# A change to a kernel

A Trainium2 kernel in raw Bass. Each change is traced through the code before it is run; then its result is given, and at the end why.

## The inputs

From the reference program:

~~~python
kernel_name = 'mk_flamingo_gated_d4_seqx_r8_3ce2c0'
~~~

The reference program's inputs, by name, type and shape:

~~~text
x: float32 [16, 128, 256]
fside_S2_0: float32 [128]
ctx_2048: float32 [16, 128, 256]
mask_BxS2_ik0: int32 [16, 128]
mask_BxSxS2_ff0: float32 [16, 128, 128]
g_xattn: float32 [4]
g_ffn: float32 [4]
L0_xattn_k: float32 [16, 256]
L0_ffn_gate_w: float32 [256, 32]
L0_ffn_w_gate: float32 [32, 256, 96]
L0_ffn_w_up: float32 [32, 256, 96]
L0_ffn_w_down: float32 [32, 96, 256]
L1_xattn_Wq: float32 [256, 256]
L1_xattn_bq: float32 [256]
L1_xattn_Wk: float32 [256, 256]
L1_xattn_bk: float32 [256]
L1_xattn_Wv: float32 [256, 256]
L1_xattn_bv: float32 [256]
L1_xattn_Wo: float32 [256, 256]
L1_xattn_bo: float32 [256]
L1_xattn_ln_gamma: float32 [256]
L1_xattn_ln_beta: float32 [256]
L1_xattn_residual_scale: float32 []
L1_ffn_W_gate: float32 [16, 256]
L1_ffn_W_qkv: float32 [768, 256]
L2_xattn_wq: float32 [256, 2048]
L2_xattn_wk: float32 [256, 512]
L2_xattn_wv: float32 [256, 512]
L2_xattn_wo: float32 [2048, 256]
L2_xattn_wk_ctx: float32 [256, 512]
L2_xattn_wv_ctx: float32 [256, 512]
L2_xattn_q_norm_w: float32 [128]
L2_xattn_k_norm_w: float32 [128]
L2_ffn_gate_w: float32 [1024, 256]
L2_ffn_gate_b: float32 [1024]
L2_ffn_val_w: float32 [1024, 256]
L2_ffn_val_b: float32 [1024]
L2_ffn_out_w: float32 [256, 1024]
L2_ffn_out_b: float32 [256]
L3_xattn_wq: float32 [256, 256]
L3_xattn_bq: float32 [256]
L3_xattn_wk: float32 [256, 256]
L3_xattn_bk: float32 [256]
L3_xattn_wv: float32 [256, 256]
L3_xattn_bv: float32 [256]
L3_xattn_wo: float32 [256, 256]
L3_xattn_bo: float32 [256]
L3_ffn_w12: float32 [8, 256, 256]
L3_ffn_w3: float32 [8, 256, 128]
L3_ffn_router_w: float32 [8, 256]
L3_ffn_expert_bias: float32 [8]
L3_ffn_sw1: float32 [1024, 256]
L3_ffn_sw2: float32 [1024, 256]
L3_ffn_sw3: float32 [256, 1024]
~~~

## The kernel

This version passes the check below. Parts that the changes do not touch are left out, as marked.

~~~python
from contextlib import ExitStack
import concourse.bass as bass
import numpy as np
from concourse import mybir
ALU = mybir.AluOpType
ACT = mybir.ActivationFunctionType
AX = mybir.AxisListType
F32 = mybir.dt.float32
BF16 = mybir.dt.bfloat16
I32 = mybir.dt.int32
U16 = mybir.dt.uint16
B, P, C = 16, 128, 256
KC = C // P
NH, HD = 16, 16
# ... lines 15 to 22 left out
class Chain:
# ... lines 24 to 28 left out
    def __call__(self, ins):
        self.n += 1
        ins.then_inc(self.sem, 1)
# ... lines 32 to 58 left out
def after(eng, sem, v):
    if not (isinstance(v, int) and v <= 0):
        eng.wait_ge(sem, v)
class Phase:
    def __init__(self, nc, name):
        self.nc, self.name, self.ctx, self.sems = nc, name, ExitStack(), []
# ... lines 65 to 75 left out
    def sb(self, name, shape, dt=F32):
        return self.ctx.enter_context(self.nc.sbuf_tensor(f"{self.name}_{name}", shape, dt))
    def ps(self, name, dt=F32):
        cols = 512 if dt == F32 else 1024
        return self.ctx.enter_context(self.nc.psum_tensor(f"{self.name}_{name}", [P, cols], dt))
    def block(self):
        return self.ctx.enter_context(self.nc.Block())
class Norm:
    def __init__(self, ph, G, ps):
        self.G, self.ps = G, ps
        self.stat_steps, self.stats_ready, self.rstd_steps, self.xn_ready, self.xT_ps, self.xT_ready = (
            ph.sem(n) for n in ("stat_steps", "stats_ready", "rstd_steps", "xn_ready", "xT_ps", "xT_ready"))
# ... lines 88 to 105 left out
    def normalise(self, dve, b, p):
        dve.wait_ge(self.rstd_steps, 2 * b + 2)
        if self.ps is not None:
            after(dve, self.xT_ps, b - 1)
        dve.tensor_scalar(self.xn[p][:], self.G["x_all"][:, b, :], self.mv[p][:, 0:1], self.rstd[p][:, 0:1],
                          ALU.subtract, ALU.mult).then_inc(self.xn_ready, 1)
# ... lines 112 to 121 left out
    def scalar(self, act, b, p):
        act.wait_ge(self.xT_ps, b + 1)
        act.activation(self.xT[p][:].rearrange("p k t -> p (k t)"), self.ps[:, 0:C],
                       ACT.Copy).then_inc(self.xT_ready, 1)
# ... lines 126 to 149 left out
def phase_hyena(nc, D, G):
    HG, HI = 16, 8
    with Phase(nc, "hyena") as ph:
# ... lines 153 to 157 left out
        with Phase(nc, "hyA") as pa:
# ... lines 159 to 161 left out
            ctx = [pa.sb(f"ctx{i}", [P, C]) for i in range(2)]
# ... lines 163 to 167 left out
            const_in, gmat_ready, m1_ready, skip_ps, evac, added = (
                pa.sem(n) for n in ("const_in", "gmat_ready", "m1_ready", "skip_ps", "evac", "added"))
# ... lines 170 to 172 left out
            def _(sp):
                sp.dma_start(blockones[:], D["c_blockones"]).then_inc(const_in, 16)
                sp.dma_start(biascol[:], D["fside_S2_0"].rearrange("(p a) -> p a", a=1)).then_inc(const_in, 16)
                for p in range(2):
                    sp.dma_start(ctx[p][:], D["ctx_2048"][p]).then_inc(ctx_in[p], 16)
# ... lines 178 to 180 left out
                with sp.Fori(0, B // 2 - 1) as i:
                    for p in range(2):
                        sp.wait_ge(added, 2 * i + p + 1)
                        sp.wait_ge(nm.xT_ps, 2 * i + p + 1)
                        sp.dma_start(ctx[p][:], D["ctx_2048"][2 * i + 2 + p]).then_inc(ctx_in[p], 16)
# ... lines 186 to 191 left out
            def _(dve):
                dve.wait_ge(const_in, 32)
                dve.tensor_scalar(gmat[:], blockones[:], biascol[:, 0:1], None, ALU.mult).then_inc(gmat_ready, 1)
                def body(b, p):
# ... lines 196 to 198 left out
                    dve.tensor_tensor(m1[p][:], xn[p][:], ctx[p][:], ALU.mult).then_inc(m1_ready, 1)
                    dve.wait_ge(skip_ps, b + 1)
                    dve.tensor_tensor(skip[p][:], pD[:, p * C:(p + 1) * C], ctx[p][:], ALU.mult).then_inc(added, 1)
                    dve.wait_ge(added, b + 1)
# ... lines 203 to 325 left out
        with Phase(nc, "hyC") as pc:
            slot = [pc.sb(f"slot{i}", [P, KC, P]) for i in range(2)]
            pB = [pc.ps(f"pB{i}") for i in range(2)]
            copied, back_ps, added = (pc.sem(n) for n in ("copied", "back_ps", "added"))
            block = pc.block()
            @block.scalar
            def _(act):
                def turn(i, p, first):
# ... lines 334 to 336 left out
                    act.activation(slot[p][:], aT[:, :, bass.ds(b * P, P)], ACT.Copy).then_inc(copied, 1)
# ... lines 338 to 343 left out
            def _(pe):
                def turn(i, p, first):
                    b = 2 * i + p
                    pe.wait_ge(copied, b + 1)
                    if not first:
                        pe.wait_ge(added, b - 1)
# ... lines 350 to 358 left out
            def _(dve):
                with dve.Fori(0, B // 2) as i:
                    for p in range(2):
                        b = 2 * i + p
                        dve.wait_ge(back_ps, b + 1)
                        dve.scalar_tensor_tensor(x_all[:, b, :], pB[p][:, 0:C], tg[:, 0:1], x_all[:, b, :],
                                                 ALU.mult, ALU.add).then_inc(added, 1)
class LaneSums:
# ... lines 367 to 369 left out
        self.D, self.G = D, G
# ... lines 371 to 390 left out
    def finish(self, dve):
        dve.wait_ge(self.summed, B + 1)
        dve.tensor_copy(self.G["lane_sums"][0:self.ROWS, :], self.part[0][:, 0:1])
# ... lines 394 to 397 left out
        self.G, self.ps = G, ps
# ... lines 399 to 431 left out
def gated_mlp(nc, G, name, gate, w_gate, w_up, w_down, hidden, chunk, weights, loaded, lanes=None):
# ... lines 433 to 435 left out
    with Phase(nc, name) as ph:
# ... lines 437 to 445 left out
        (xT_ready, gu_ps, silu_done, hid_done, hidw_done, hT_ps, hT_ready, down_done, out_ps, added) = (
            ph.sem(n) for n in ("xT_ready", "gu_ps", "silu_done", "hid_done", "hidw_done", "hT_ps", "hT_ready",
# ... lines 448 to 464 left out
        def _(pool):
            def copy(b, p):
                pool.tensor_copy(xT[p][:], G["xnT"][:, :, bass.ds(b * P, P)]).then_inc(xT_ready, 1)
# ... lines 468 to 484 left out
        def _(pe):
            for s in loaded:
                pe.wait_ge(*s)
            def up(b, p, c, q, old):
                if c == 0:
                    pe.wait_ge(xT_ready, b + 1)
# ... lines 491 to 508 left out
            def down(b, p, c, q):
                pe.wait_ge(hT_ready, q + 1)
                if c == 0 and not (isinstance(b, int) and b < 2):
                    pe.wait_ge(added, b - 1)
# ... lines 513 to 528 left out
        def _(act):
# ... lines 530 to 536 left out
            def evacuate(c, q, old):
                act.wait_ge(hT_ps, q + 1)
                if old:
                    act.wait_ge(down_done, q - 1)
                act.activation(hT[c % 2][:].rearrange("p k t -> p (k t)"), pT[c % 2][:, 0:chunk],
                               ACT.Copy).then_inc(hT_ready, 1)
# ... lines 543 to 545 left out
        def _(dve):
            def finish(b, p):
                dve.wait_ge(down_done, b * NC + NC)
                x = G["x_all"][:, b, :]
                dve.scalar_tensor_tensor(x, pO[p][:, 0:C], G["tg"][:, gate:gate + 1], x,
                                         ALU.mult, ALU.add).then_inc(added, 1)
# ... lines 552 to 572 left out
def phase_gating0(nc, D, G):
    NE, TOPK = 32, 8
    CAP = 2 * (B * P * TOPK // NE)
    with Phase(nc, "gate0") as ph:
        pT, pL, pR = ph.ps("pT"), ph.ps("pL"), ph.ps("pR")
        nm = Norm(ph, G, pT)
        probs, replaced = ph.sb("probs", [P, B, NE]), ph.sb("replaced", [P, B, NE])
        mask, maskb = ph.sb("mask", [P, B, NE]), ph.sb("maskb", [P, B, NE], BF16)
        before, beforeb = ph.sb("before", [P, B, NE]), ph.sb("beforeb", [P, B, NE], BF16)
        top = ph.sb("top", [P, B, 8])
        red, rec = ph.sb("red", [P, B]), ph.sb("rec", [P, B])
        lower = ph.sb("lower", [P, P], BF16)
        onesb = ph.sb("onesb", [P, P], BF16)
        const_in, logits, steps, exp_done, masks, ranks = (
            ph.sem(n) for n in ("const_in", "logits", "steps", "exp_done", "masks", "ranks"))
# ... lines 588 to 597 left out
        def _(pe):
            pe.wait_ge(*G["loaded"]["small"])
            pe.wait_ge(const_in, 32)
            def turn(b, p):
                pe.wait_ge(nm.xT_ready, b + 1)
# ... lines 603 to 612 left out
        def _(act):
# ... lines 614 to 626 left out
            act.activation(probs[:], probs[:], ACT.Exp).then_inc(exp_done, 1)
        @block.vector
        def _(dve):
# ... lines 630 to 636 left out
            dve.wait_ge(exp_done, 1)
# ... lines 638 to 659 left out
    def __init__(self, ph, G, ps_q, ps_k, k_tiles=4):
        self.G, self.ps_q, self.ps_k, self.kt = G, ps_q, ps_k, k_tiles
# ... lines 662 to 686 left out
        last = pe.matmul(out, lhsT=xT[:, k, :], rhs=w[:, k, cols], start=(k == 0), stop=(k == KC - 1))
    return last
def phase_l1_attention(nc, D, G):
    W = G["W"]
    with Phase(nc, "l1x") as ph:
        pT, pQK, pV, pTq, pTk = (ph.ps(n) for n in ("pT", "pQK", "pV", "pTq", "pTk"))
        pS = [ph.ps("pS0"), ph.ps("pS1")]
        pO = ph.ps("pO")
        nm = Norm(ph, G, pT)
# ... lines 696 to 700 left out
        den, rec = ph.sb("den", [P, NH]), ph.sb("rec", [P, NH])
# ... lines 702 to 710 left out
        (mask_in, consts, cT_ready, qkv_ps, v_ready, sc_ps, clipped, exp_done, pv_done, den_steps, att_ready,
         attT_ps, attT_ready, out_ps, delta_ready, stats1, stats2, rstd2, zed_ready, tail_pool) = (
            ph.sem(n) for n in ("mask_in", "consts", "cT_ready", "qkv_ps", "v_ready", "sc_ps", "clipped", "exp_done",
# ... lines 714 to 745 left out
        def _(pe):
# ... lines 747 to 750 left out
            def qkv(b, p):
                pe.wait_ge(nm.xT_ready, b + 1)
# ... lines 753 to 767 left out
            def values(b, p, s):
                pe.wait_ge(exp_done, 4 * b + s + 1)
                if s == 0:
                    after(pe, att_ready, b)
                for m in range(4):
                    h = 4 * m + s
                    last = pe.matmul(pO[:, h * (HD + 1):(h + 1) * (HD + 1)], lhsT=ex[s % 2][:, m, :],
                                     rhs=v[p][:, h, :], start=True, stop=True)
                last.then_inc(pv_done, 1)
            def turn_out(b, p):
                pe.wait_ge(att_ready, b + 1)
                pe.wait_ge(nm.xT_ready, min(b + 3, B) if isinstance(b, int) else b + 3)
# ... lines 780 to 782 left out
            def out(b, p):
                pe.wait_ge(attT_ready, b + 1)
                pe.wait_ge(v_ready, min(b + 3, B) if isinstance(b, int) else b + 3)
                project(pe, pV[:, C:2 * C], attT, W["L1_xattn_Wo"]).then_inc(out_ps, 1)
# ... lines 787 to 792 left out
        def _(act):
            def exp(b, p, s):
                act.wait_ge(clipped, 4 * b + s + 1)
                after(act, pv_done, 4 * b + s - 1)
                act.activation(ex[s % 2][:].rearrange("p m t -> p (m t)"), sc[s % 2][:],
                               ACT.Exp).then_inc(exp_done, 1)
# ... lines 799 to 809 left out
        def _(dve):
# ... lines 811 to 840 left out
            def divide(b, p):
                o = pO[:, 0:NH * (HD + 1)].rearrange("p (h d) -> p h d", h=NH)
                dve.wait_ge(pv_done, 4 * b + 4)
                dve.tensor_scalar(den[:], o[:, :, HD:HD + 1].rearrange("p h d -> p (h d)"), 1.0 + 1e-8, None,
                                  ALU.mult).then_inc(den_steps, 1)
                dve.wait_ge(den_steps, 2 * b + 1)
                dve.reciprocal(rec[:], den[:]).then_inc(den_steps, 1)
                dve.wait_ge(den_steps, 2 * b + 2)
                after(dve, attT_ps, b)
                dve.tensor_tensor(heads(att[:]), o[:, :, 0:HD], bc(rec[:], HD), ALU.mult).then_inc(att_ready, 1)
            def out(b, p):
                dve.wait_ge(out_ps, b + 1)
# ... lines 853 to 869 left out
class HeadSoftmax:
    def __init__(self, ph, G, tq, pS, pP, pO, mask_id, mask_of, v_of, k_of):
        self.G, self.tq, self.pS, self.pP, self.pO = G, tq, pS, pP, pO
        self.mask_id, self.mask_of, self.v_of, self.k_of = mask_id, mask_of, v_of, k_of
        self.sc_ps, self.max_ready, self.exp_done, self.pT_ps, self.pT_ready, self.pv_done, self.norm_steps, self.normalised = (
            ph.sem(n) for n in ("sc_ps", "max_ready", "exp_done", "pT_ps", "pT_ready", "pv_done", "norm_steps",
                                "normalised"))
        self.negmax = [ph.sb(f"negmax{i}", [P, 4]) for i in range(2)]
        self.ex = [ph.sb(f"ex{i}", [P, 4, P]) for i in range(2)]
        self.exT = [ph.sb(f"exT{i}", [P, 4, P]) for i in range(2)]
        self.sums = [ph.sb(f"sums{i}", [P, 4, 4]) for i in range(2)]
        self.rec = ph.sb("rec", [P, NH])
# ... lines 882 to 892 left out
    def turn(self, pe, b, p, s):
        pe.wait_ge(self.exp_done, 4 * b + s + 1)
# ... lines 895 to 897 left out
        last.then_inc(self.pT_ps, 1)
    def values(self, pe, b, p, s):
        pe.wait_ge(self.pT_ready, 4 * b + s + 1)
        if s == 0:
            after(pe, self.normalised, b)
        for m in range(4):
            h = 4 * m + s
            last = pe.matmul(self.pO[:, h * HD:(h + 1) * HD], lhsT=self.exT[s % 2][:, m, :], rhs=self.v_of(p, h),
                             start=True, stop=True)
        last.then_inc(self.pv_done, 1)
# ... lines 908 to 914 left out
    def exp(self, act, b, p, s):
# ... lines 916 to 919 left out
        for m in range(4):
            ins = act.activation(self.ex[s % 2][:, m, :], self.pS[s % 2][:, m * P:(m + 1) * P], ACT.Exp,
                                 bias=self.negmax[s % 2][:, m:m + 1], accum_out=self.sums[p][:, m, s:s + 1])
        ins.then_inc(self.exp_done, 1)
# ... lines 924 to 930 left out
    def evacuate(self, dve, b, p, s):
        dve.wait_ge(self.pT_ps, 4 * b + s + 1)
        after(dve, self.pv_done, 4 * b + s - 1)
        dve.tensor_copy(self.exT[s % 2][:].rearrange("p m t -> p (m t)"), self.pP[:]).then_inc(self.pT_ready, 1)
# ... lines 935 to 940 left out
    def normalise(self, dve, out, b, p):
        dve.wait_ge(self.exp_done, 4 * b + 4)
        dve.reciprocal(self.rec[:], self.sums[p][:].rearrange("p m s -> p (m s)")).then_inc(self.norm_steps, 1)
        dve.wait_ge(self.pv_done, 4 * b + 4)
        dve.wait_ge(self.norm_steps, b + 1)
        dve.tensor_tensor(heads(out), heads(self.pO[:, 0:C]), bc(self.rec[:], HD),
                          ALU.mult).then_inc(self.normalised, 1)
def phase_l1_ffn(nc, D, G):
    W = G["W"]
    with Phase(nc, "l1f") as ph:
        pT, pQK, pV, pTq = (ph.ps(n) for n in ("pT", "pQK", "pV", "pTq"))
        pS = [ph.ps("pS0"), ph.ps("pS1")]
        pP, pO = ph.ps("pP"), ph.ps("pO")
        nm = Norm(ph, G, pT)
# ... lines 955 to 963 left out
        const_in, qkv_ps, gate_neg, gate_exp, steps, qkv_read, added = (
            ph.sem(n) for n in ("const_in", "qkv_ps", "gate_neg", "gate_exp", "steps", "qkv_read", "added"))
# ... lines 966 to 980 left out
        def _(pe):
# ... lines 982 to 989 left out
            def qkv(b, p):
                pe.wait_ge(nm.xT_ready, b + 1)
# ... lines 992 to 996 left out
        def _(act):
            def gate(b, p):
                act.wait_ge(gate_neg, b + 1)
                act.activation(g[:], pV[:, C:C + NH], ACT.Exp, bias=one[:, 0:1],
                               accum_out=total[:, 0:1]).then_inc(gate_exp, 1)
# ... lines 1002 to 1004 left out
        def _(dve):
# ... lines 1006 to 1036 left out
            def divide(b, p):
                sm.normalise(dve, att[:], b, p)
                dve.wait_ge(sm.normalised, b + 1)
                x = G["x_all"][:, b, :]
                dve.scalar_tensor_tensor(x, att[:], G["tg"][:, 5:6], x, ALU.mult, ALU.add).then_inc(added, 1)
            pipeline(dve, order, {"stats": lambda b, p: nm.vector(dve, b, p),
                                  "normalise": lambda b, p: nm.normalise(dve, b, p), "qkv": gate, "pick": pick,
                                  "rows": rows, "divide": divide,
                                  "ternary": lambda b, p: ternary.vector(dve, b, p), **sm.vector_steps(dve)})
def phase_l3_attention(nc, D, G):
    W = G["W"]
    with Phase(nc, "l3x") as ph:
        pT, pQK, pO, pTq, pTk = (ph.ps(n) for n in ("pT", "pQK", "pO", "pTq", "pTk"))
        pS = [ph.ps("pS0"), ph.ps("pS1")]
        pP = ph.ps("pP")
        nm = Norm(ph, G, None)
# ... lines 1053 to 1055 left out
        mask = [ph.sb(f"mask{i}", [P, P]) for i in range(2)]
        qwT = {n: ph.sb(f"w{n}T", [P, KC, C], BF16) for n in "qo"}
        sw = {n: ph.sb(f"sw{n}", [P, C]) for n in "qo"}
        bias = {n: ph.sb(f"b{n}", [P, C]) for n in "qo"}
# ... lines 1060 to 1069 left out
        (wsteps, w_ps, w_read, cT_ready, xq_ps, xqT_ready, kv_read, qkv_ps, q_steps, aq_ps, aqT_ready,
         out_ps, out_read, out_steps, added) = (
            ph.sem(n) for n in ("wsteps", "w_ps", "w_read", "cT_ready", "xq_ps", "xqT_ready", "kv_read", "qkv_ps",
                                "q_steps", "aq_ps", "aqT_ready", "out_ps", "out_read", "out_steps", "added"))
        mask_in = [ph.sem(f"mask_in{i}") for i in range(2)]
        sm = HeadSoftmax(ph, G, tq, pS, pP, pO, G["ident"],
                         lambda p: mask[p][:].unsqueeze(1).to_broadcast([P, 4, P]),
                         lambda p, h: v[p][:, h * HD:(h + 1) * HD], lambda p, m: tq.kT[p][:, m, :])
        order = (("stats", 0), ("xq", 1), ("S1", 2), ("P0", 2), ("quantA", 3), ("normalise", 0), ("S2", 2), ("P1", 2),
                 ("aq", 3), ("V0", 2), ("quantX", 0), ("qkv", 1), ("S3", 2), ("P2", 2), ("rows", 1), ("V1", 2),
                 ("P3", 2), ("turn", 1), ("out", 3), ("V2", 2), ("S0", 1), ("V3", 2), ("divide", 2))
        block = ph.block()
        @block.sync
        def _(sp):
            for p in range(2):
                sp.dma_start(mask[p][:], D["mask_BxSxS2_ff0"][p]).then_inc(mask_in[p], 16)
            with sp.Fori(0, B // 2 - 1) as i:
                for p in range(2):
                    sp.wait_ge(sm.sc_ps, 4 * (2 * i + p + 1))
                    sp.dma_start(mask[p][:], D["mask_BxSxS2_ff0"][2 * i + 2 + p]).then_inc(mask_in[p], 16)
        @block.gpsimd
        def _(pool):
            def stats(b, p):
                nm.pool(pool, b, p)
                if not (isinstance(b, int) and b < 2):
# ... lines 1095 to 1098 left out
        def _(pe):
            for j, n in enumerate("qo"):
                pe.wait_ge(wsteps, 12 * j + 10)
                for ko in range(KC):
                    for ki in range(KC):
                        last = pe.transpose(pTb[:, (2 * ko + ki) * P:(2 * ko + ki + 1) * P],
                                            wq8[:, ko, ki * P:(ki + 1) * P], G["identb"][:])
                last.then_inc(w_ps, 1)
                for ko in range(KC):
                    pe.wait_ge(wsteps, 12 * j + 11 + ko)
                    pe.matmul(pQK[:, ko * P:(ko + 1) * P], lhsT=scale_cols[:], rhs=G["ident"][:], start=True,
                              stop=True).then_inc(w_ps, 1)
                pe.wait_ge(w_read, 2 * j + 2)
            def latest(b):
                return min(b + 3, B) if isinstance(b, int) else b + 3
            def turn_x(b, p):
# ... lines 1115 to 1117 left out
                for k in range(KC):
                    last = pe.transpose(pTb[:, k * P:(k + 1) * P], qx.q[:, k * P:(k + 1) * P], G["identb"][:])
                last.then_inc(xq_ps, 1)
            def turn_a(b, p):
# ... lines 1122 to 1124 left out
                for k in range(KC):
                    last = pe.transpose(pTb[:, C + k * P:C + (k + 1) * P], qa.q[:, k * P:(k + 1) * P], G["identb"][:])
# ... lines 1127 to 1135 left out
            def out(b, p):
                pe.wait_ge(aqT_ready, b + 1)
                pe.wait_ge(kv_read, latest(b))
                project(pe, pT[:, C:2 * C], aqT, qwT["o"]).then_inc(out_ps, 1)
# ... lines 1140 to 1145 left out
        def _(act):
# ... lines 1147 to 1150 left out
            def turn_a(b, p):
                act.wait_ge(aq_ps, b + 1)
                after(act, out_ps, b)
# ... lines 1154 to 1157 left out
        def _(dve):
# ... lines 1159 to 1161 left out
            for j, n in enumerate("qo"):
# ... lines 1163 to 1166 left out
                ch(dve.reciprocal(winv[:], wamax[:]))
# ... lines 1168 to 1180 left out
                dve.tensor_scalar(bias[n][:], W[f"L3_b{n}"][:, 0, :], {"q": 0.25, "o": 1.0}[n], None, ALU.mult)
# ... lines 1182 to 1187 left out
            def rows(b, p):
# ... lines 1189 to 1194 left out
                if not (isinstance(b, int) and b < 2):
# ... lines 1196 to 1198 left out
                dve.tensor_tensor(tq.q[:, :, 0:HD], heads(qpre[:]), heads(bias["q"][:]), ALU.add
                                  ).then_inc(tq.rows_ready, 1)
            def out(b, p):
                dve.wait_ge(out_ps, b + 1)
# ... lines 1203 to 1206 left out
                dve.tensor_tensor(outp[:], outp[:], bias["o"][:], ALU.add).then_inc(out_steps, 1)
                dve.wait_ge(out_steps, 2 * b + 2)
                x = G["x_all"][:, b, :]
                dve.scalar_tensor_tensor(x, outp[:], G["tg"][:, 3:4], x, ALU.mult, ALU.add).then_inc(added, 1)
            pipeline(dve, order, {**sm.vector_steps(dve), "stats": lambda b, p: nm.vector(dve, b, p),
                                  "normalise": lambda b, p: nm.normalise(dve, b, p), "quantX": quant_x,
                                  "quantA": quant_a, "rows": rows,
                                  "out": out, "divide": lambda b, p: sm.normalise(dve, att[:], b, p)})
class Quant:
    def __init__(self, ph, G, name, n, floor, peak_floor=None):
        self.G, self.floor, self.peak_floor = G, floor, peak_floor
# ... lines 1218 to 1222 left out
    def rounded(self, dve, b, x, x_ready, x_count=1, p=0):
# ... lines 1224 to 1233 left out
        dve.reciprocal(self.inv[:], step[:]).then_inc(self.steps, 1)
# ... lines 1235 to 1240 left out
def phase_l2_attention(nc, D, G):
    W, x_all = G["W"], G["x_all"]
    D4 = 4 * P
    with Phase(nc, "l2x") as ph:
        pT, pQ, pTq, pOT = (ph.ps(n) for n in ("pT", "pQ", "pTq", "pOT"))
        pS, pP = [ph.ps("pS0"), ph.ps("pS1")], [ph.ps("pP0"), ph.ps("pP1")]
        nm = Norm(ph, G, pT)
# ... lines 1248 to 1251 left out
        cos_q, sin_q, cos_k, sin_k = (ph.sb(n, [P, P]) for n in ("cos_q", "sin_q", "cos_k", "sin_k"))
        cos, sin, wrow = ph.sb("cos", [P, P]), ph.sb("sin", [P, P]), ph.sb("wrow", [P, 2, P])
        mask = ph.sb("mask", [P, 2, 2, P], BF16)
        square = [ph.sb(f"square{i}", [P, 4, P]) for i in range(2)]
        ssq = [ph.sb(f"ssq{i}", [P, 4]) for i in range(2)]
        rms_q = [ph.sb(f"rms_q{i}", [P, 4]) for i in range(4)]
        rms_k = [ph.sb(f"rms_k{i}", [P, 4]) for i in range(2)]
# ... lines 1259 to 1268 stand in the diff
                 "rec_ready", "prob_ready", "pT_ps", "pT_read_a", "pT_read_v", "ot_ps", "ot_read", "out_ps", "added")
        S = {n: ph.sem(n) for n in names}
        spare = G["spare"]
        block = ph.block()
        def run(eng, prepare0, slot, finish):
            prepare0()
            for g in range(4):
                slot(0, 0, g, False)
            with eng.Fori(0, B // 2 - 1) as i:
                for g in range(4):
                    slot(2 * i + 1, 1, g, False)
                for g in range(4):
                    slot(2 * i + 2, 0, g, False)
            for g in range(4):
                slot(B - 1, 1, g, True)
            finish()
        @block.sync
        def _(sp):
            for dst, src in ((cos[:], D["c_cos"]), (sin[:], D["c_sin"]), (mask[:].bitcast(U16), D["c_mask2"]),
                             (wrow[:, 0, :], D["L2_q_norm"].partition_broadcast(P)),
# ... lines 1289 to 1294 stand in the diff
            if u == 1:
                return W["l2_wkc"], slice(None)
            return W["l2_wq"], slice((u - 2) * D4, (u - 1) * D4)
        @block.tensor
        def _(pe):
            pe.wait_ge(*G["loaded"]["l2"])
            pe.wait_ge(S["const_in"], 96)
            def proj(b, p, u):
                U = 6 * b + u
                after(pe, S["sq_done"], U)
                after(pe, S["mul_done"], U)
                if u == 0:
                    pe.wait_ge(nm.xT_ready, b + 1)
                    pe.wait_ge(cT_sem, b + 1)
                w, cols = unit_w(u)
                project(pe, pQ[:], cT[p] if u == 1 else nm.xT[p], w, cols).then_inc(S["proj_ps"], 1)
            cT_sem = S["cT_ready"]
            def trans(b, p, u):
                U = 6 * b + u
                if u < 2:
                    pe.wait_ge(S["krows_ready"], 2 * b + u + 1)
                    src = krows
                else:
                    pe.wait_ge(S["add_done"], 5 * b + u)
                    src = rows[u % 2]
                after(pe, S["turn_read"], U)
                for h in range(4):
                    last = pe.transpose(pTq[:, h * P:(h + 1) * P], src[:, h, :], G["ident"][:])
                last.then_inc(S["turned"], 1)
# ... lines 1324 to 1411 stand in the diff
            def squares(b, p, u):
                act.wait_ge(S["proj_ps"], 6 * b + u + 1)
                for h in range(4):
                    ins = act.activation(square[u % 2][:, h, :], pQ[:, h * P:(h + 1) * P], ACT.Square,
                                         accum_out=ssq[u % 2][:, h:h + 1])
                ins.then_inc(S["sq_done"], 1)
            def evacuate(b, p, u):
                act.wait_ge(S["turned"], 6 * b + u + 1)
                t = pTq[:].rearrange("p (h k) -> p h k", h=4)
                dst = qT[u % 2][:] if u >= 2 else kT[p][:, :, 1 - u, :]
                act.activation(dst, t, ACT.Copy).then_inc(S["turn_read"], 1)
# ... lines 1423 to 1477 stand in the diff
                U = 6 * b + u
                r = rms_k[u] if u < 2 else rms_q[u - 2]
                pool.wait_ge(S["sq_done"], U + 1)
                pool.tensor_tensor(r[:], ssq[u % 2][:], eps128[:], ALU.add).then_inc(S["rms_steps"], 1)
                pool.wait_ge(S["rms_steps"], 2 * U + 1)
                pool.tensor_tensor(r[:], r[:], G["minus_half"][:, 0:4], ALU.pow).then_inc(S["rms_steps"], 1)
                if u != 1:
                    pool.wait_ge(S["mul_done"], U + 1)
                    pool.tensor_tensor(rows[u % 2][:], part[u % 2][0][:], part[u % 2][1][:],
                                       ALU.add).then_inc(S["add_done"], 1)
            def ctx(b, p):
                pool.tensor_copy(cT[p][:], G["ctxT"][:, :, bass.ds(b * P, P)]).then_inc(S["cT_ready"], 1)
            def prepare0():
                ctx(0, 0)
                nm.pool(pool, 0, 0)
                for u in range(4):
                    unit(0, 0, u)
            def slot(b, p, g, last):
                if g == 0 and not last:
                    nm.pool(pool, b + 1, 1 - p)
# ... lines 1498 to 1508 stand in the diff
            dve.wait_ge(S["const_in"], 96)
            H = P // 2
            for j, (c, s) in enumerate(((cos_q, sin_q), (cos_k, sin_k))):
                dve.tensor_tensor(c[:], cos[:], wrow[:, j, :], ALU.mult)
                dve.tensor_tensor(s[:, 0:H], sin[:, 0:H], wrow[:, j, H:P], ALU.mult)
                dve.tensor_tensor(s[:, H:P], sin[:, H:P], wrow[:, j, 0:H], ALU.mult).then_inc(S["tables"], 1)
            dve.wait_ge(S["tables"], 2)
            def wide(t):
                return t.unsqueeze(1).to_broadcast([P, 4, t.shape[1]])
            def mul(b, p, u):
                U = 6 * b + u
                q = pQ[:].rearrange("p (h d) -> p h d", h=4)
                dve.wait_ge(S["sq_done"], U + 1)
                if u == 1:
                    dve.tensor_tensor(part[1][0][:], q, wide(wrow[:, 1, :]), ALU.mult).then_inc(S["mul_done"], 1)
                    return
                c, s = (cos_k, sin_k) if u == 0 else (cos_q, sin_q)
                a, r = part[u % 2]
                dve.tensor_tensor(a[:], q, wide(c[:]), ALU.mult)
                dve.tensor_tensor(r[:, :, 0:H], q[:, :, H:P], wide(s[:, 0:H]), ALU.mult)
                dve.tensor_tensor(r[:, :, H:P], q[:, :, 0:H], wide(s[:, H:P]), ALU.mult).then_inc(S["mul_done"], 1)
            def key_norm(b, p, u):
                if u == 0:
                    dve.wait_ge(S["add_done"], 5 * b + 1)
                    src = rows[0]
                else:
                    dve.wait_ge(S["rms_steps"], 2 * (6 * b + u) + 2)
                    dve.wait_ge(S["mul_done"], 6 * b + u + 1)
                    src = part[1][0]
                after(dve, S["turned"], 6 * b + (u if u else -4))
                dve.scalar_tensor_tensor(krows[:], src[:], float(np.sqrt(P)), bc(rms_k[u][:], P), ALU.mult,
                                         ALU.mult).then_inc(S["krows_ready"], 1)
            def maxima(b, g):
                N = 4 * b + g
                for j in range(2):
                    c = slice(2 * j, 2 * j + 2)
                    dve.wait_ge(S["sc_ps"], 2 * N + j + 1)
                    dve.tensor_reduce(negmax[:, c], pS[j][:].rearrange("p (h k) -> p h k", h=2), AX.X, ALU.max,
                                      negate=True).then_inc(S["max_steps"], 1)
                    dve.wait_ge(S["max_steps"], 2 * N + j + 1)
                    dve.tensor_tensor(nb[:, c], negmax[:, c], rms_q[g][:, c], ALU.mult).then_inc(S["nb_ready"], 1)
            def divide(b, g):
                N = 4 * b + g
# ... lines 1552 to 1602 stand in the diff
    HT = HID // P
    with Phase(nc, "l2f") as ph:
        pX, pH = ph.ps("pX", BF16), ph.ps("pH", BF16)
        pG = [ph.ps(f"pG{i}") for i in range(2)]
        pV = [ph.ps(f"pV{i}") for i in range(2)]
        pO = [ph.ps(f"pO{i}") for i in range(2)]
        nm = Norm(ph, G, None)
# ... lines 1610 to 1613 left out
        scale = [ph.sb(f"scale{i}", [P, 1]) for i in range(2)]
        step = [ph.sb(f"step{i}", [P, 2]) for i in range(2)]
        gate, val, hid = ph.sb("gate", [P, HID]), ph.sb("val", [P, HID]), ph.sb("hid", [P, HID])
        (const_in, bias_ready, xq_ps, xqT_ready, gv_ps, scaled, gate_ready, silu_done, val_ready, hid_done,
         hq_ps, hqT_ready, out_ps, out_scale, x_ready, added) = (
            ph.sem(n) for n in ("const_in", "bias_ready", "xq_ps", "xqT_ready", "gv_ps", "scaled", "gate_ready",
                                "silu_done", "val_ready", "hid_done", "hq_ps", "hqT_ready", "out_ps", "out_scale",
                                "x_ready", "added"))
        order = (("stats", 0), ("xq", 1), ("GV0", 1), ("hq", 2), ("normalise", 0), ("GV1", 1), ("quantX", 0),
# ... lines 1623 to 1635 left out
        def _(pe):
            def turn_x(b, p):
                pe.wait_ge(qx.ready, b + 1)
                after(pe, xqT_ready, b)
                for k in range(KC):
                    last = pe.transpose(pX[:, k * P:(k + 1) * P], qx.q[:, k * P:(k + 1) * P], G["identb"][:])
# ... lines 1642 to 1648 left out
            def turn_h(b, p):
                pe.wait_ge(qh.ready, b + 1)
                after(pe, hqT_ready, b)
                for t in range(HT):
                    last = pe.transpose(pH[:, t * P:(t + 1) * P], qh.q[:, t * P:(t + 1) * P], G["identb"][:])
                last.then_inc(hq_ps, 1)
            def out(b, p):
                pe.wait_ge(hqT_ready, b + 1)
                after(pe, added, b - 1)
# ... lines 1658 to 1660 left out
                last.then_inc(out_ps, 1)
# ... lines 1662 to 1664 left out
        def _(act):
            def turn_x(b, p):
                act.wait_ge(xq_ps, b + 1)
                if not (isinstance(b, int) and b < 2):
# ... lines 1669 to 1673 left out
            def turn_h(b, p):
                act.wait_ge(hq_ps, b + 1)
                after(act, out_ps, b)
                act.activation(hqT[:].rearrange("p k t -> p (k t)"), pH[:], ACT.Copy).then_inc(hqT_ready, 1)
            def quant_h(b, p):
                act.wait_ge(qh.steps, 4 * b + 4)
                after(act, hq_ps, b)
                act.activation(qh.q[:], qh.y[:], ACT.Copy, bias=-ROUND).then_inc(qh.ready, 1)
# ... lines 1682 to 1684 left out
        def _(dve):
# ... lines 1686 to 1708 left out
            def quant_h(b, p):
                after(dve, qh.ready, b)
                qh.rounded(dve, b, hid[:], hid_done, 2, p)
                dve.tensor_scalar(scale[p][:], qh.step[p][:], gam[:, 2:3], G["tg"][:, 6:7], ALU.mult,
                                  ALU.mult).then_inc(out_scale, 1)
            def add(b, p):
# ... lines 1715 to 1718 left out
                dve.wait_ge(out_ps, b + 1)
                dve.scalar_tensor_tensor(x, pO[p][:, 0:C], scale[p][:, 0:1], x, ALU.mult, ALU.add).then_inc(added, 1)
            pipeline(dve, order, {"stats": lambda b, p: nm.vector(dve, b, p),
                                  "normalise": lambda b, p: nm.normalise(dve, b, p),
# ... lines 1723 to 1726 left out
def phase_gating3(nc, D, G):
    NE = 8
    with Phase(nc, "gate3") as ph:
        pT, pL = ph.ps("pT"), ph.ps("pL")
        nm = Norm(ph, G, pT)
        bias = ph.sb("bias", [P, NE])
        score, pick = ph.sb("score", [P, B, NE]), ph.sb("pick", [P, B, NE])
        top, replaced = ph.sb("top", [P, B, 8]), ph.sb("replaced", [P, B, NE])
        red, rec = ph.sb("red", [P, B]), ph.sb("rec", [P, B])
        const_in, logits, steps, exp_done = (ph.sem(n) for n in ("const_in", "logits", "steps", "exp_done"))
# ... lines 1737 to 1742 left out
        def _(sp):
            sp.dma_start(bias[:], D["L3_expert_bias"].partition_broadcast(P)).then_inc(const_in, 16)
        @block.tensor
        def _(pe):
            def body(b, p):
                pe.wait_ge(nm.xT_ready, b + 1)
# ... lines 1749 to 1751 left out
        def _(act):
# ... lines 1753 to 1765 left out
            act.activation(score[:].rearrange("p b e -> p (b e)"), pL[:, 0:B * NE], ACT.Exp,
                           scale=-1.0).then_inc(exp_done, 1)
        @block.vector
        def _(dve):
# ... lines 1770 to 1772 left out
            dve.wait_ge(exp_done, 1)
            dve.wait_ge(const_in, 16)
            ch(dve.tensor_scalar(score[:], score[:], 1.0, None, ALU.add))
            ch(dve.reciprocal(score[:], score[:]))
            ch(dve.tensor_tensor(pick[:], score[:], bias[:].unsqueeze(1).to_broadcast([P, B, NE]), ALU.add))
# ... lines 1778 to 1786 left out
            ch(dve.reciprocal(rec[:], red[:]))
            dve.tensor_tensor(G["w_all"][:], score[:], bc(rec[:], NE), ALU.mult)
def program(nc, D, out):
    with ExitStack() as top:
        def sb(name, shape, dt=F32):
            return top.enter_context(nc.sbuf_tensor(name, shape, dt))
        G = {}
        G["x_all"] = sb("x_all", [P, B, C])
        G["ctxT"] = sb("ctxT", [P, KC, B * P])
        G["ident"], G["identb"] = sb("ident", [P, P]), sb("identb", [P, P], BF16)
# ... lines 1797 to 1963 left out
~~~

## The check

Each version is built for the chip and then run in the instruction-level simulator with its race detector on. The run must end, and the outputs must be finite and agree with the reference within bounds. A version can fail by a data race, a semaphore race, a deadlock, NaN or inf, wrong values, a read of memory that it has not written, or a refusal by the build. The simulator fills memory that was never written with NaN and refuses most reads of bytes that still belong to an earlier tile.

## Change 1, to the kernel above

~~~diff
--- before.py
+++ after.py
@@ -1259,10 +1259,11 @@
         part = [[ph.sb(f"part{i}{j}", [P, 4, P]) for j in range(2)] for i in range(2)]
         rows = [ph.sb(f"rows{i}", [P, 4, P]) for i in range(2)]
         krows = ph.sb("krows", [P, 4, P])
-        prob = ph.sb("prob", [P, 4, 2 * P])
+        prob = [ph.sb(f"prob{i}", [P, 4, 2 * P]) for i in range(2)]
         probT = ph.sb("probT", [P, 2, 4, P])
         oT = ph.sb("oT", [P, 4, P])
-        negmax, nb, sums, rec = (ph.sb(n, [P, 4]) for n in ("negmax", "nb", "sums", "rec"))
+        negmax, nb, rec = (ph.sb(n, [P, 4]) for n in ("negmax", "nb", "rec"))
+        sums = [ph.sb(f"sums{i}", [P, 4]) for i in range(2)]
         eps128 = ph.sb("eps128", [P, 4])
         names = ("const_in", "tables", "cT_ready", "proj_ps", "sq_done", "mul_done", "rms_steps", "add_done",
                  "krows_ready", "turned", "turn_read", "v_ps", "v_read", "sc_ps", "max_steps", "nb_ready", "exp_done",
@@ -1289,6 +1290,10 @@
                              (wrow[:, 1, :], D["L2_k_norm"].partition_broadcast(P)),
                              (eps128[:], D["c_eps128"])):
                 sp.dma_start(dst, src).then_inc(S["const_in"], 16)
+        def before(b, p, g, k):
+            return (b, p, g - k) if g >= k else (b - 1, 1 - p, g - k + 4)
+        def at_least(b, g, k):
+            return not isinstance(b, int) or 4 * b + g >= k
         def unit_w(u):
             if u == 0:
                 return W["l2_wk"], slice(None)
@@ -1324,88 +1329,94 @@
             def value_rows(b, p, which):
                 n = 2 * b + (1 - which)
                 after(pe, S["v_read"], n)
+                after(pe, S["ot_read"], 4 * b)
                 project(pe, pOT[:], (cT if which == 0 else nm.xT)[p], W["l2_wvc"] if which == 0 else W["l2_wv"]
                         ).then_inc(S["v_ps"], 1)
             def scores(b, p, g):
                 N = 4 * b + g
                 pe.wait_ge(S["turn_read"], 6 * b + g + 3)
+                after(pe, S["exp_done"], 2 * N)
                 for j in range(2):
-                    pe.matmul(pS[j][:], lhsT=G["identb"][:], rhs=mask[:].rearrange("p a b c -> p (a b c)"),
-                              start=True, stop=True)
+                    pe.matmul(pS[j][:].rearrange("p (h a k) -> p h a k", h=2, a=2)[:, :, 1, :], lhsT=G["identb"][:],
+                              rhs=mask[:, :, 1, :], start=True, stop=True)
                     for h in range(2):
                         last = pe.matmul(pS[j][:, h * 2 * P:(h + 1) * 2 * P], lhsT=qT[g % 2][:, 2 * j + h, :],
                                          rhs=kT[p][:, g, :, :].rearrange("p a k -> p (a k)"), start=False, stop=True,
                                          skip_group_check=True)
                     last.then_inc(S["sc_ps"], 1)
-            def values(b, p, g):
+            def values(b, p, g, n_rows):
                 N = 4 * b + g
                 pe.wait_ge(S["pT_read_a"], N + 1)
                 pe.wait_ge(S["pT_read_v"], N + 1)
-                final = isinstance(b, int) and b == B - 1
-                pe.wait_ge(S["v_read"], 2 * b + (2 if g < 2 or final else g + 1))
+                pe.wait_ge(S["v_read"], n_rows)
                 for a in range(2):
                     last = pe.matmul(pOT[:], lhsT=v[p][:, a, g * P:(g + 1) * P],
                                      rhs=probT[:, a, :, :].rearrange("p h t -> p (h t)"), start=(a == 0),
                                      stop=(a == 1))
                 last.then_inc(S["ot_ps"], 1)
-            def output(b, g):
+            def output(b, p, g):
                 pe.wait_ge(S["ot_read"], 4 * b + g + 1)
+                after(pe, S["added"], 4 * b + g)
                 for h in range(4):
                     last = pe.matmul(pT[:, C:2 * C], lhsT=oT[:, h, :], rhs=W["l2_wo"][:, 4 * g + h, :],
                                      start=(h == 0), stop=(h == 3))
                 last.then_inc(S["out_ps"], 1)
-            def turn_probs(b, g):
+            def turn_probs(b, p, g):
                 for j in range(2):
                     pe.wait_ge(S["prob_ready"], 2 * (4 * b + g) + j + 1)
                     for h in range(2):
                         for a in range(2):
                             last = pe.transpose(pP[j][:, (2 * h + a) * P:(2 * h + a + 1) * P],
-                                                prob[:, 2 * j + h, a * P:(a + 1) * P], G["ident"][:])
+                                                prob[g % 2][:, 2 * j + h, a * P:(a + 1) * P], G["ident"][:])
                     last.then_inc(S["pT_ps"], 1)
             def prepare0():
                 nm.tensor(pe, 0, 0)
                 proj(0, 0, 0)
+                proj(0, 0, 1)
+                trans(0, 0, 0)
                 value_rows(0, 0, 1)
-                trans(0, 0, 0)
-                proj(0, 0, 1)
-                value_rows(0, 0, 0)
+                proj(0, 0, 2)
                 trans(0, 0, 1)
-                proj(0, 0, 2)
+                proj(0, 0, 3)
                 trans(0, 0, 2)
-                proj(0, 0, 3)
             def slot(b, p, g, last):
-                first = isinstance(b, int) and b == 0 and g == 0
                 scores(b, p, g)
-                if not first:
-                    values(b if g else b - 1, p if g else 1 - p, (g - 1) % 4)
+                if at_least(b, g, 1):
+                    turn_probs(*before(b, p, g, 1))
+                if g == 2:
+                    trans(b, p, 5)
                 if g < 2:
                     proj(b, p, g + 4)
                 elif not last:
-                    if g == 2:
-                        proj(b + 1, 1 - p, 0)
-                    else:
-                        proj(b + 1, 1 - p, 2)
-                if not first:
-                    output(b if g else b - 1, (g - 1) % 4)
-                if g < 3:
+                    proj(b + 1, 1 - p, 1 if g == 2 else 3)
+                if at_least(b, g, 2):
+                    if g == 1 and not last:
+                        pe.wait_ge(nm.xT_ready, b + 2)
+                    output(*before(b, p, g, 2))
+                if g >= 2 and not last:
+                    trans(b + 1, 1 - p, g - 2)
+                if at_least(b, g, 1):
+                    values(*before(b, p, g, 1), 2 * b + (1 if g == 0 else 2))
+                if g < 2:
                     trans(b, p, g + 3)
-                elif not last:
-                    trans(b + 1, 1 - p, 1)
-                turn_probs(b, g)
+                if g == 0:
+                    value_rows(b, p, 0)
                 if not last:
                     if g == 0:
+                        after(pe, S["added"], 4 * b - 1)
                         nm.tensor(pe, b + 1, 1 - p)
+                    if g == 1:
+                        proj(b + 1, 1 - p, 0)
                     if g == 2:
+                        proj(b + 1, 1 - p, 2)
+                    if g == 3:
+                        trans(b + 1, 1 - p, 2)
                         value_rows(b + 1, 1 - p, 1)
-                        trans(b + 1, 1 - p, 0)
-                        proj(b + 1, 1 - p, 1)
-                    if g == 3:
-                        value_rows(b + 1, 1 - p, 0)
-                        trans(b + 1, 1 - p, 2)
-                        proj(b + 1, 1 - p, 3)
             def finish():
-                values(B - 1, 1, 3)
-                output(B - 1, 3)
+                turn_probs(B - 1, 1, 3)
+                output(B - 1, 1, 2)
+                values(B - 1, 1, 3, 2 * B)
+                output(B - 1, 1, 3)
             run(pe, prepare0, slot, finish)
         @block.scalar
         def _(act):
@@ -1423,55 +1434,66 @@
             def value_rows(b, p, which):
                 act.wait_ge(S["v_ps"], 2 * b + (1 - which) + 1)
                 act.activation(v[p][:, which, :], pOT[:], ACT.Copy).then_inc(S["v_read"], 1)
-            def exps(b, g):
+            def exps(b, g, j):
                 N = 4 * b + g
-                for j in range(2):
-                    act.wait_ge(S["nb_ready"], 2 * N + j + 1)
-                    for h in (2 * j, 2 * j + 1):
-                        ins = act.activation(prob[:, h, :], pS[j][:, (h % 2) * 2 * P:(h % 2 + 1) * 2 * P], ACT.Exp,
-                                             scale=rms_q[g][:, h:h + 1], bias=nb[:, h:h + 1],
-                                             accum_out=sums[:, h:h + 1])
-                    ins.then_inc(S["exp_done"], 1)
-            def values(b, g):
+                act.wait_ge(S["nb_ready"], 2 * N + j + 1)
+                after(act, S["pT_ps"], 2 * N - 2)
+                for h in (2 * j, 2 * j + 1):
+                    ins = act.activation(prob[g % 2][:, h, :], pS[j][:, (h % 2) * 2 * P:(h % 2 + 1) * 2 * P], ACT.Exp,
+                                         scale=rms_q[g][:, h:h + 1], bias=nb[:, h:h + 1],
+                                         accum_out=sums[g % 2][:, h:h + 1])
+                ins.then_inc(S["exp_done"], 1)
+            def values(b, p, g):
                 act.wait_ge(S["ot_ps"], 4 * b + g + 1)
+                after(act, S["out_ps"], 4 * b + g)
                 act.activation(oT[:].rearrange("p h t -> p (h t)"), pOT[:], ACT.Copy).then_inc(S["ot_read"], 1)
-            def probs(b, g):
+            def probs(b, p, g):
                 act.wait_ge(S["pT_ps"], 2 * (4 * b + g) + 1)
                 act.activation(probT[:, :, 0:2, :], pP[0][:].rearrange("p (h a t) -> p a h t", h=2, a=2),
                                ACT.Copy).then_inc(S["pT_read_a"], 1)
             def prepare0():
                 nm.scalar(act, 0, 0)
                 squares(0, 0, 0)
+                squares(0, 0, 1)
+                evacuate(0, 0, 0)
                 value_rows(0, 0, 1)
-                evacuate(0, 0, 0)
-                squares(0, 0, 1)
-                value_rows(0, 0, 0)
+                squares(0, 0, 2)
                 evacuate(0, 0, 1)
-                squares(0, 0, 2)
+                squares(0, 0, 3)
                 evacuate(0, 0, 2)
-                squares(0, 0, 3)
             def slot(b, p, g, last):
-                first = isinstance(b, int) and b == 0 and g == 0
-                exps(b, g)
-                if not first:
-                    values(b if g else b - 1, (g - 1) % 4)
+                exps(b, g, 0)
+                if at_least(b, g, 1):
+                    probs(*before(b, p, g, 1))
+                exps(b, g, 1)
+                if g == 2:
+                    evacuate(b, p, 5)
                 if g < 2:
                     squares(b, p, g + 4)
                 elif not last:
-                    squares(b + 1, 1 - p, 0 if g == 2 else 2)
-                if g < 3:
+                    squares(b + 1, 1 - p, 1 if g == 2 else 3)
+                if g >= 2 and not last:
+                    evacuate(b + 1, 1 - p, g - 2)
+                if at_least(b, g, 1):
+                    values(*before(b, p, g, 1))
+                if g < 2:
                     evacuate(b, p, g + 3)
-                elif not last:
-                    evacuate(b + 1, 1 - p, 1)
-                probs(b, g)
+                if g == 0:
+                    value_rows(b, p, 0)
                 if not last:
                     if g == 0:
                         nm.scalar(act, b + 1, 1 - p)
-                    if g >= 2:
-                        value_rows(b + 1, 1 - p, 3 - g)
-                        evacuate(b + 1, 1 - p, 0 if g == 2 else 2)
-                        squares(b + 1, 1 - p, 1 if g == 2 else 3)
-            run(act, prepare0, slot, lambda: values(B - 1, 3))
+                    if g == 1:
+                        squares(b + 1, 1 - p, 0)
+                    if g == 2:
+                        squares(b + 1, 1 - p, 2)
+                    if g == 3:
+                        evacuate(b + 1, 1 - p, 2)
+                        value_rows(b + 1, 1 - p, 1)
+            def finish():
+                probs(B - 1, 1, 3)
+                values(B - 1, 1, 3)
+            run(act, prepare0, slot, finish)
         @block.gpsimd
         def _(pool):
             def unit(b, p, u):
@@ -1498,11 +1520,13 @@
                 if g < 2:
                     unit(b, p, g + 4)
                 elif not last:
-                    unit(b + 1, 1 - p, 0 if g == 2 else 2)
-                if g == 1 and not last:
-                    ctx(b + 1, 1 - p)
-                if g >= 2 and not last:
                     unit(b + 1, 1 - p, 1 if g == 2 else 3)
+                if not last:
+                    if g == 1:
+                        ctx(b + 1, 1 - p)
+                        unit(b + 1, 1 - p, 0)
+                    if g == 2:
+                        unit(b + 1, 1 - p, 2)
             run(pool, prepare0, slot, lambda: None)
         @block.vector
         def _(dve):
@@ -1552,51 +1576,57 @@
                 for j in range(2):
                     c = slice(2 * j, 2 * j + 2)
                     dve.wait_ge(S["exp_done"], 2 * N + j + 1)
-                    dve.reciprocal(rec[:, c], sums[:, c]).then_inc(S["rec_ready"], 1)
+                    dve.reciprocal(rec[:, c], sums[g % 2][:, c]).then_inc(S["rec_ready"], 1)
                     dve.wait_ge(S["rec_ready"], 2 * N + j + 1)
                     for h in (2 * j, 2 * j + 1):
-                        ins = dve.tensor_scalar(prob[:, h, :], prob[:, h, :], rec[:, h:h + 1], None, ALU.mult)
+                        ins = dve.tensor_scalar(prob[g % 2][:, h, :], prob[g % 2][:, h, :], rec[:, h:h + 1], None,
+                                                ALU.mult)
                     ins.then_inc(S["prob_ready"], 1)
-            def add_out(b, g):
+            def add_out(b, p, g):
                 dve.wait_ge(S["out_ps"], 4 * b + g + 1)
                 after(dve, S["added"], 4 * b + g)
                 x = x_all[:, b, :]
                 dve.scalar_tensor_tensor(x, pT[:, C:2 * C], G["tg"][:, 2:3], x, ALU.mult,
                                          ALU.add).then_inc(S["added"], 1)
-            def probs(b, g):
+            def probs(b, p, g):
                 dve.wait_ge(S["pT_ps"], 2 * (4 * b + g) + 2)
                 dve.tensor_copy(probT[:, :, 2:4, :], pP[1][:].rearrange("p (h a t) -> p a h t", h=2, a=2)
                                 ).then_inc(S["pT_read_v"], 1)
             def prepare0():
                 nm.front(dve, 0, 0)
                 mul(0, 0, 0)
+                mul(0, 0, 1)
                 key_norm(0, 0, 0)
-                mul(0, 0, 1)
                 key_norm(0, 0, 1)
                 mul(0, 0, 2)
                 mul(0, 0, 3)
             def slot(b, p, g, last):
-                first = isinstance(b, int) and b == 0 and g == 0
                 maxima(b, g)
                 if g == 0 and not last:
                     nm.vector(dve, b + 1, 1 - p)
+                if at_least(b, g, 1):
+                    probs(*before(b, p, g, 1))
+                if g >= 2 and not last:
+                    key_norm(b + 1, 1 - p, g - 2)
+                divide(b, g)
                 if g < 2:
                     mul(b, p, g + 4)
                 elif not last:
-                    mul(b + 1, 1 - p, 0 if g == 2 else 2)
-                if not first:
-                    add_out(b if g else b - 1, (g - 1) % 4)
-                divide(b, g)
-                if g == 0 and not last:
-                    nm.normalise(dve, b + 1, 1 - p)
-                if g == 2 and not last:
-                    key_norm(b + 1, 1 - p, 0)
-                probs(b, g)
-                if g >= 2 and not last:
                     mul(b + 1, 1 - p, 1 if g == 2 else 3)
-                if g == 2 and not last:
-                    key_norm(b + 1, 1 - p, 1)
-            run(dve, prepare0, slot, lambda: add_out(B - 1, 3))
+                if at_least(b, g, 2):
+                    add_out(*before(b, p, g, 2))
+                if not last:
+                    if g == 0:
+                        nm.normalise(dve, b + 1, 1 - p)
+                    if g == 1:
+                        mul(b + 1, 1 - p, 0)
+                    if g == 2:
+                        mul(b + 1, 1 - p, 2)
+            def finish():
+                probs(B - 1, 1, 3)
+                add_out(B - 1, 1, 2)
+                add_out(B - 1, 1, 3)
+            run(dve, prepare0, slot, finish)
 def phase_l2_ffn(nc, D, G):
     W, gam = G["W"], G["w_mean"]
     HID = 1024
~~~

### Trace

**Step 1. Hunks in order.**
- 1259: `prob` and `sums` become pairs indexed by `g % 2`. `prob` adds 4·256·4 = 4096 bytes per partition and `sums` adds 16.
- 1289: helpers `before` and `at_least`.
- PE: `value_rows` gains a wait on `ot_read`. `scores` gains a wait on `exp_done` and writes the mask only into the a=1 columns of `pS[j]`. `values` takes `n_rows`. `output` waits on `added`. `turn_probs` reads `prob[g % 2]`. `prepare0`, `slot` and `finish` are reordered, so probs and values now trail scores by one slot and output trails by two.
- ACT: `exps` is split by j and waits on `pT_ps`; `values` waits on `out_ps`; probs move one slot later.
- Pool: units 0 and 2 of the next batch move to the ends of slots 1 and 2.
- DVE: `divide` is indexed by `g % 2`; probs, `add_out`, `key_norm` and `mul` are reordered.

**Step 2. Space and names.** Growth is 4112 bytes per partition. The total cannot be formed, because allocations such as `qT`, `kT`, `v` are left out. `before` and `at_least` stand in the phase body before every engine body that calls them. `sums[g % 2]` and `prob[g % 2]` are used on all of their printed reads and writes. No refusal is visible.

**Step 3. Does the narrower mask matmul leave a=0 columns wrong?** The first matmul is `start=True` into `[:, :, 1, :]`, 2×128 = 256 columns of one bank. The Trainium skill's PSUM page says that such a matmul clears the bits over the whole 2 KiB bank for the written quadrants. The following `start=False` matmul of head 0 covers columns 0..255: the a=0 part finds clear bits and overwrites, the a=1 part adds to the mask. Head 1 does the same. This equals the old result if the a=0 half of `c_mask2` is zero, and that table's contents are not printed. `kT[...1 - u...]` puts context keys (u=1) at a=0, which fits an unmasked half.

**Step 4. `pS` reuse.** `scores` waits `exp_done >= 2*N`. At N=1 that is 2, both halves of the previous slot, so ACT's reads are over before the overwrite. DVE's `tensor_reduce` of the same bank precedes `nb_ready`, which those exps awaited. Closed.

**Step 5. Projection chain.** PE projects u = 0,1,2,3 in the prologue, 4 in slot 0, 5 in slot 1, then next batch 0 at the end of slot 1, 1 and 2 in slot 2, 3 in slot 3. ACT squares and DVE mul run in that same order. The waits `sq_done >= U` and `mul_done >= U` match one increment each. Transposes: 0,1,2 in the prologue, then 3, 4, 5 and next 0 in slot 2, next 1 and 2 in slot 3. ACT evacuations agree. Pool unit order 4, 5, 0, 1, 2, 3 agrees as well.

`rows[0]` of unit 0 is read by `key_norm` before DVE issues `mul` of unit 2, and Pool's unit 2 waits for that `mul_done`. `part[1][0]` is read by `key_norm(.,1)` before `mul(.,3)`. In slot 2, `mul(b+1,1)` rewrites `part[1][0]` after `key_norm(b+1,0)` waited `add_done >= 5(b+1)+1`, which is later than unit 5. These hold.

**Step 6. Prob buffers.** `exps(b,g,j)` waits `pT_ps >= 2N-2`. For N=2 that is 2, both transposes of N=0, which read `prob[0]`. The buffer is free.

**Step 7. `pT` sharing.** Norm uses columns 0:C and `output` columns C:2C of one bank. For b=0 the first output is in slot 2. `proj(1,1,0)` at the end of slot 1 has already waited `nm.xT_ready >= 2`, so ACT's read of the bank is finished. In later batches slot 1 has its own `xT_ready >= b + 2` wait. No collision in the first batch.

**Step 8. `pOT` sharing: can the new wait in `value_rows` be met?** The line is `after(pe, S["ot_read"], 4 * b)`, where b is the batch whose value rows are formed. `ot_read` is incremented only by ACT `values`, once per group, and that needs `ot_ps >= 4*b+g+1` from PE `values`.

First calls: prologue `value_rows(0,0,1)` has v = 0 and is skipped; slot 0 `value_rows(0,0,0)` also skips. PE `values` calls for batch 0:
- slot 0: `at_least(0,0,1)` is false, so none.
- slot 1: `values(0,0,0)`, `ot_ps` = 1.
- slot 2: `values(0,0,1)`, `ot_ps` = 2.
- slot 3: `values(0,0,2)`, `ot_ps` = 3.

Later in slot 3 stands `if g == 3: trans(b + 1, 1 - p, 2)` and `value_rows(b + 1, 1 - p, 1)`. This is `value_rows(1,1,1)`, whose wait is `ot_read >= 4`. The available count is 3.

**Step 9. Who could supply the fourth increment?** It comes from ACT `values(0,0,3)`, issued in slot (1,0), after waiting `ot_ps >= 4`. The fourth `ot_ps` is PE `values(*before(1,1,0,1))` = `values(0,0,3)`, also in slot (1,0). PE runs its stream in order and that matmul stands behind the blocked wait. No other printed instruction increments `ot_ps` or `ot_read`. ACT reaches its own `value_rows(1,1,1)`, waiting `v_ps >= 3`, which PE never gives; DVE goes on to `maxima(1,0)` and waits on `sc_ps >= 9`, never reached.

**Step 10. Does the count depend on schedule?** `after` skips only an int ≤ 0; here v is 4. Slots (0,0..3) are unrolled before `Fori`, so the values are plain integers. For `which == 0` in slot (b,0), `values(b-1,3)` is issued before `value_rows`, so 4b would be reachable there. Only the `which == 1` call, one slot earlier, asks for one too many.

**Step 11. Remaining places.** In slots 0 to 3, `values` asks `v_read >= 2` from slot 1 on, met by both batch 0 value rows. `output(0,0,0)` in slot 2 waits `ot_read >= 1`, and `output(0,0,1)` in slot 3 waits for 2 and `added >= 1`; `add_out(0,0,0)` is in DVE's slot 2. ACT's `values` of slot 3 waits `out_ps >= 2`, given by `output(0,0,1)` earlier in PE's slot 3. Nothing before the blocked wait fails.

**Step 12. Weighing.** The wait of step 8 is certain on every schedule and comes in the last slot of batch 0. No race or wrong read was found ahead of it. The space total and mask table are minor unknowns. The forecast is a hang in the L2 attention phase, with PE at `ot_read >= 4` and the count at 3.

Verdict before the run: it deadlocks (chance of passing: 3 in 100).

### Result

The version failed with a data race.

~~~text
RaceCondition: Single-core race (core 0)
WRITE(l2x_ssq1) without proper synchronization with prior op READ(l2x_ssq1) which is Pool instruction #434, but this WRITE is only synchronized with Pool instructions through #433.
Prior Instruction I-6986 :  PL TensorTensor wait:S[l2x_sq_done]>=8 out=[dt.float32@l2x_rms_k1_set:[[4, 128], [1, 4]]] in=[dt.float32@l2x_ssq1_set:[[4, 128], [1, 4]], dt.float32@l2x_eps128_set:[[4, 128], [1, 4]]] op=AluOpType.add  update:S[l2x_rms_steps]++1
Current Instruction I-6490 : ACT Activation wait:S[l2x_proj_ps]>=10 out=[dt.float32@l2x_square1_set:[[512, 128], [1, 128]], dt.float32@l2x_ssq1_set:[[4, 128], [1, 1]]] in=[dt.float32@l2x_pQ_set:[[512, 128], [1, 128]], 0, 1, 0] func=ActivationFunctionType.Square 
~~~

## Trying a fix

ACT's write of `ssq[1]`, awaiting `proj_ps >= 10`, is `squares` for U = 9; Pool's read, awaiting `sq_done >= 8`, is unit U = 7. `squares` never waits for Pool. Formerly `key_norm(1, 1)`, which awaits Pool's `rms_steps`, preceded `mul(1, 2)`, and the projection of U = 9 awaits that `mul_done`. The change puts `mul(b + 1, 1 - p, 2)` in slot 2, before `key_norm`, and PE's `proj` 3 before `trans` 1, so neither path orders the read. `squares` must await Pool's first step of unit U - 2, count 2(U - 2) + 1 = 2U - 3; waiting there keeps the new order. Steps 8 to 10 found a second fault behind it: `value_rows(1, 1, 1)` needs `ot_read >= 4` with 3 available. Its last `pOT` reader is number 4b - which.

~~~diff
--- before.py
+++ after.py
@@ -1330,5 +1330,5 @@
                 n = 2 * b + (1 - which)
                 after(pe, S["v_read"], n)
-                after(pe, S["ot_read"], 4 * b)
+                after(pe, S["ot_read"], 4 * b - which)
                 project(pe, pOT[:], (cT if which == 0 else nm.xT)[p], W["l2_wvc"] if which == 0 else W["l2_wv"]
                         ).then_inc(S["v_ps"], 1)
@@ -1423,4 +1423,5 @@
             def squares(b, p, u):
                 act.wait_ge(S["proj_ps"], 6 * b + u + 1)
+                after(act, S["rms_steps"], 2 * (6 * b + u) - 3)
                 for h in range(4):
                     ins = act.activation(square[u % 2][:, h, :], pQ[:, h * P:(h + 1) * P], ACT.Square,
~~~

The new wait orders ACT's overwrite after Pool's read of the same buffer in every batch; Pool's unit U - 2 stands in an earlier slot or earlier in the same one and needs nothing from `squares` U, so no cycle appears. Its next increment awaits the counted one. The `ot_read` count becomes 3 for the call in slot 3 and stays 4 in the next slot 0, both reachable. Left-out norm lines, the mask table and register use remain risks. Chance of passing: 85 in 100.

The patched version passed the check.

The patched version passed, so neither the race nor the hang of step 8 is left in the simulator; it was not run on a chip. The patch cures both faults and keeps the change's new order. Neither hunk was tested alone. At u = 3 `squares` now waits for Pool's first step of unit U - 2; for the other units a transpose ahead of the projection already gives that order, so their wait is spare.

## Why change 1 failed

The rule is that engines are ordered only through semaphores; it comes from the message, the code and the Trainium skill's overview. Before the change more than one chain protected `ssq[1]`. Besides the one through `mul_done`, slot 3 issued `trans(b + 1, 1 - p, 1)` ahead of `proj(b + 1, 1 - p, 3)`; that transpose waits for `krows_ready`, and `key_norm` for u = 1 waits for `rms_steps`.

The second fault has its own rule: a wait may ask only for increments that do not themselves stand behind it. PE's matmul that leads to the fourth `ot_read` stands behind the wait for it.

A chip has the same unordered pair, so a late Pool read could take unit 9's sums for the key norm; no chip was run.

The trace in hindsight. Step 5 went wrong. It checked `rows`, `part[1][0]` and the `sq_done`/`mul_done` counts, then wrote "These hold". It never took up `ssq[u % 2]`, and so took matching unit order on each engine as enough. Listing the waits before `squares` for U = 9 would have shown that none of them covers `rms_steps` 15. For the neighbouring units a transpose ahead of the projection still covers the read: `trans(1, 1, 0)` precedes `proj(1, 1, 2)`, and `trans(0, 0, 5)` precedes `proj(1, 1, 1)`.

Step 11's "Nothing before the blocked wait fails" is therefore false, and step 12 missed the race: `proj` for u = 3 stands before `value_rows` in slot 3.

The deadlock of steps 8 to 10 recounts correctly. It was not seen in a run, because the race stopped the simulator first. In the patched version `4 * b - which` asks for 3, which can be met.

To carry over. When the order of instructions is changed, here projections against transposes, list every reused scratch tile that another engine reads, here `ssq`, and for each overwrite name the wait, or the chain of waits, that proves each such reader finished. A certain deadlock later in the slot does not rule out a race that the detector meets earlier.
